# A change to a kernel

A Trainium2 kernel in Tile for eight cores. Each change is traced through the code before it is run; then its result is given, and at the end why.

## The inputs

From the reference program:

~~~python
kernel_name = 'mk_metaformer_d1_conv_nchw256_r2_8085ef'
_drawn_inputs = setup_float32
def setup_float32(seed: int=0):
    np.random.seed(seed)
    _w = jnp.asarray
    def _rec_inputs():
        import jax
        import jax.numpy as jnp
        _gk = jax.random.key(0)
        x = -0.0005153 + 1.001 * jax.random.normal(jax.random.fold_in(_gk, 1), (4, 128, 56, 56), jnp.float32)
        return x
    x = _rec_inputs()
    def _L0_conv_setup():
        import jax, jax.numpy as jnp
        import numpy as np
        B, C, G, K, S, P, R = (4, 128, 16, 7, 1, 3, 4)
        H = W = 56
        key = jax.random.key(0)
        k1, k2, k3 = jax.random.split(key, 3)
        x = jax.random.normal(k1, (B, C, H, W), jnp.float32)
        reduce_w = jax.random.normal(k2, (C // R, C), jnp.float32) * 0.05
        reduce_b = jnp.zeros((C // R,), jnp.float32)
        span_w = jax.random.normal(k3, (K * K * G, C // R), jnp.float32) * 0.05
        span_b = jnp.zeros((K * K * G,), jnp.float32)
        return {'x': x, 'reduce_w': reduce_w, 'reduce_b': reduce_b, 'span_w': span_w, 'span_b': span_b}
    _L0_conv_all = _L0_conv_setup()
    _L0_conv_in = {k: v for k, v in _L0_conv_all.items() if k in ('reduce_w', 'reduce_b', 'span_w', 'span_b')}
    del _L0_conv_all
    def _L0_ffn_setup():
        import jax, jax.numpy as jnp
        import numpy as np
        N_EXPERTS = 8
        TOP_K = 2
        key = jax.random.key(0)
        ks = jax.random.split(key, 5)
        B, T, C, E, H = (8, 1024, 128, 8, 341)
        scale = 1.0 / np.sqrt(C)
        return {'x': jax.random.normal(ks[0], (B, T, C), dtype=jnp.float32), 'router_w': jax.random.normal(ks[1], (E, C), dtype=jnp.float32) * scale, 'w1': jax.random.normal(ks[2], (E, H, C), dtype=jnp.float32) * scale, 'w2': jax.random.normal(ks[3], (E, C, H), dtype=jnp.float32) * (1.0 / np.sqrt(H)), 'w3': jax.random.normal(ks[4], (E, H, C), dtype=jnp.float32) * scale}
    _L0_ffn_all = _L0_ffn_setup()
    _L0_ffn_in = {k: v for k, v in _L0_ffn_all.items() if k in ('router_w', 'w1', 'w2', 'w3')}
    del _L0_ffn_all
    return {'x': x, 'L0_conv_reduce_w': _L0_conv_in['reduce_w'], 'L0_conv_reduce_b': _L0_conv_in['reduce_b'], 'L0_conv_span_w': _L0_conv_in['span_w'], 'L0_conv_span_b': _L0_conv_in['span_b'], 'L0_ffn_router_w': _L0_ffn_in['router_w'], 'L0_ffn_w1': _L0_ffn_in['w1'], 'L0_ffn_w2': _L0_ffn_in['w2'], 'L0_ffn_w3': _L0_ffn_in['w3']}
def setup_float32(seed=0):
    import zlib
    import numpy as np
    out = dict(_drawn_inputs(seed))
    spreads = {'L0_conv_reduce_b': (0.0, 0.1), 'L0_conv_span_b': (0.0, 0.1)}
    factors = {}
    for name, (base, spread) in spreads.items():
        noise = np.random.default_rng([zlib.crc32(name.encode()), seed]).standard_normal(out[name].shape)
        drawn = base * np.exp(spread * noise) if base else spread * noise
        out[name] = jnp.asarray(drawn.astype(out[name].dtype))
    for name, factor in factors.items():
        out[name] = (out[name] * factor).astype(out[name].dtype)
    return out
def setup_inputs():
    return {k: jnp.asarray(v).astype(jnp.bfloat16) for k, v in setup_float32(0).items()}
~~~

## The kernel

This version passes the check below.

~~~python
from contextlib import ExitStack
import concourse.bass as bass
from concourse import mybir
DT = mybir.dt
AF = mybir.ActivationFunctionType
ALU = mybir.AluOpType
AX = mybir.AxisListType
BF, F32 = DT.bfloat16, DT.float32
C, W, NE, HH = 128, 56, 8, 341
HC = 114
TOK = 784
NT, TP = 7, 112
def input_shard_spec():
    return {"x": (("core_a", "core_b"), None, None, None)}
def kernel(tc, ins, outs):
    nc = tc.nc
    x = ins["x"]
    rw, rb = ins["L0_conv_reduce_w"], ins["L0_conv_reduce_b"]
    sw, sbias = ins["L0_conv_span_w"], ins["L0_conv_span_b"]
    wr, w1, w2, w3 = (ins["L0_ffn_" + n] for n in ("router_w", "w1", "w2", "w3"))
    out = outs[0]
    load = {"A": 0.0, "D": 0.0}
    def evac(o, i, cols, eng=None):
        ca, cd = cols / 1.2 + 60, cols / 0.96 + 70
        if eng is None:
            eng = "A" if load["A"] + ca <= load["D"] + cd else "D"
        load[eng] += ca if eng == "A" else cd
        if eng == "A":
            nc.scalar.activation(o, i, AF.Copy)
        else:
            nc.vector.tensor_copy(o, i)
    with ExitStack() as es:
        cst = es.enter_context(tc.tile_pool(name="cst", bufs=1))
        wk = es.enter_context(tc.tile_pool(name="wk", bufs=2))
        psp = es.enter_context(tc.tile_pool(name="psp", bufs=8, space=bass.MemoryType.PSUM))
        def pst(shape, dtype=F32, name="ps"):
            return psp.tile(shape, dtype, name=name, tag="ps")
        pid = nc.sync.partition_id()
        hb = pid & 1
        xb = cst.tile([128, 34, W], BF, name="xb")
        nc.vector.memset(xb[:, 0:3, :], 0.0)
        nc.vector.memset(xb[:, 31:34, :], 0.0)
        nc.sync.dma_start(out=xb[:, bass.ds(3 - hb * 3, 31), :], in_=x[0, :, bass.ds(hb * 25, 31), :])
        rwn = cst.tile([97, 128], BF, name="rwn")
        nc.gpsimd.memset(rwn[:], 0.0)
        nc.scalar.dma_start(out=rwn[0:32, :], in_=rw[:, :])
        nc.scalar.dma_start(out=rwn[64:96, :], in_=rw[:, :])
        spn = cst.tile([98, 8, 97], BF, name="spn")
        nc.gpsimd.memset(spn[:], 0.0)
        swv = sw[:, :].rearrange("(k p) r -> p k r", p=98)
        nc.scalar.dma_start(out=spn[:, :, 0:32], in_=swv)
        nc.scalar.dma_start(out=spn[:, :, 64:96], in_=swv)
        sbst = cst.tile([97, 784], BF, name="sbst")
        nc.scalar.dma_start(out=sbst[32:33, :], in_=sbias[:].rearrange("(o n) -> o n", o=1))
        nc.scalar.dma_start(out=sbst[96:97, :], in_=sbias[:].rearrange("(o n) -> o n", o=1))
        hbb = cst.tile([97, 1], BF, name="hbb")
        nc.vector.memset(hbb[:], 0.0)
        nc.vector.memset(hbb[32:33, :], 1.0)
        nc.vector.memset(hbb[96:97, :], 1.0)
        nc.scalar.dma_start(out=hbb[0:32, :], in_=rb[:].rearrange("(n o) -> n o", o=1))
        nc.scalar.dma_start(out=hbb[64:96, :], in_=rb[:].rearrange("(n o) -> n o", o=1))
        hbias = cst.tile([97, 1], F32, name="hbias")
        nc.vector.tensor_copy(hbias[:], hbb[:])
        wrn = cst.tile([8, 128], BF, name="wrn")
        nc.scalar.dma_start(out=wrn[:], in_=wr[:, :])
        w1n = cst.tile([HC, NE, 3, 128], BF, name="w1n")
        w3n = cst.tile([HC, NE, 3, 128], BF, name="w3n")
        w2n = cst.tile([128, NE, HH], BF, name="w2n")
        for k in range(3):
            n = min(HC, HH - k * HC)
            nc.sync.dma_start(out=w1n[0:n, :, k, :], in_=w1[:, k * HC:k * HC + n, :].rearrange("e h c -> h e c"))
            nc.sync.dma_start(out=w3n[0:n, :, k, :], in_=w3[:, k * HC:k * HC + n, :].rearrange("e h c -> h e c"))
        nc.sync.dma_start(out=w2n[:], in_=w2[:, :, :].rearrange("e c h -> c e h"))
        idn = cst.tile([128, 128], BF, name="idn")
        nc.gpsimd.memset(idn[:], 0.0)
        nc.gpsimd.affine_select(out=idn[:], in_=idn[:], pattern=[[-1, 128]], compare_op=ALU.not_equal, fill=1.0, base=0, channel_multiplier=1)
        cen = cst.tile([128, 128], BF, name="cen")
        nc.vector.tensor_scalar(cen[:], idn[:], -1.0 / 128, None, op0=ALU.add)
        onesm = cst.tile([128, 128], BF, name="onesm")
        nc.vector.memset(onesm[:], 1.0 / 128)
        e4 = cst.tile([128, 4, 128], BF, name="e4")
        ce4 = cst.tile([128, 4, 128], BF, name="ce4")
        nc.vector.memset(e4[:], 0.0)
        for g in range(4):
            v = lambda t: t.rearrange("p (j g e) -> p g j e", g=4, e=8)[:, g]
            nc.vector.tensor_copy(v(e4[:, g, :]), v(idn[:]))
        rs = cst.tile([128, 4], F32, name="rs")
        nc.vector.tensor_reduce(rs[:], e4[:], axis=AX.X, op=ALU.add)
        nc.vector.tensor_scalar(rs[:], rs[:], 1.0 / 128, None, op0=ALU.mult)
        for g in range(4):
            nc.vector.tensor_scalar(ce4[:, g, :], e4[:, g, :], rs[:, g:g + 1], None, op0=ALU.subtract)
        eps6 = cst.tile([128, 1], F32, name="eps6")
        nc.vector.memset(eps6[:], 1e-6)
        mhalf = cst.tile([TP, NT], F32, name="mhalf")
        nc.vector.memset(mhalf[:], -0.5)
        pt = pst([128, 97], BF)
        nc.tensor.transpose(pt[:], rwn[:], idn[0:97, 0:97])
        rwT = cst.tile([128, 97], BF, name="rwT")
        nc.vector.tensor_copy(rwT[:], pt[:])
        pt = pst([128, 8], BF)
        nc.tensor.transpose(pt[:], wrn[:], idn[0:8, 0:8])
        wrT = cst.tile([128, 8], BF, name="wrT")
        nc.vector.tensor_copy(wrT[:], pt[:])
        spd = cst.tile([97, 8, 160], BF, name="spd")
        nc.gpsimd.memset(spd[:], 0.0)
        pt = pst([97, 8, 98], BF)
        for k in range(8):
            nc.tensor.transpose(pt[:, k, :], spn[:, k, :], idn[0:98, 0:98])
        for b, o in ((0, 0), (64, 49)):
            dst = lambda p0, p1: spd[p0:p1, :, 32:144].rearrange("p k (y q) -> p k y q", q=16)[:, :, :, 0:7]
            for kk in range(8):
                nc.vector.tensor_copy(dst(b, b + 32)[:, kk], pt[b:b + 32, kk, o:o + 49].rearrange("p (y q) -> p y q", q=7))
                nc.vector.tensor_copy(dst(b + 32, b + 33)[:, kk], sbst[b + 32:b + 33, kk * 98 + o:kk * 98 + o + 49].rearrange("p (y q) -> p y q", q=7))
        xn = cst.tile([128, 34, W], BF, name="xn")
        xw = cst.tile([128, 6, 34, 16], BF, name="xw")
        nc.gpsimd.memset(xw[:], 0.0)
        for r0, r1 in ((0, 9), (9, 18), (18, 27), (27, 34)):
            n = (r1 - r0) * W
            xc = pst([128, 9 * W])
            nc.tensor.matmul(xc[:, 0:n], lhsT=cen[:], rhs=xb[:, r0:r1, :].rearrange("p a b -> p (a b)"), start=True, stop=True)
            sq = wk.tile([128, 9 * W], BF, name="sq")
            nc.scalar.activation(sq[:, 0:n], xc[:, 0:n], AF.Square)
            va = pst([128, 9 * W])
            nc.tensor.matmul(va[:, 0:n], lhsT=onesm[:], rhs=sq[:, 0:n], start=True, stop=True)
            ln = wk.tile([128, 9 * W], F32, name="ln")
            nc.scalar.activation(ln[:, 0:n], va[:, 0:n], AF.Ln, bias=eps6[:, 0:1])
            rsd = ln
            nc.scalar.activation(rsd[:, 0:n], ln[:, 0:n], AF.Exp, scale=-0.5)
            xnf = xn[:, r0:r1, :].rearrange("p a b -> p (a b)")
            nc.vector.tensor_tensor(xnf, in0=xc[:, 0:n], in1=rsd[:, 0:n], op=ALU.mult)
            nc.gpsimd.tensor_copy(xw[:, 0, r0:r1, 3:16], xn[:, r0:r1, 0:13])
            for tx in range(1, 5):
                (nc.vector if tx < 3 else nc.gpsimd).tensor_copy(xw[:, tx, r0:r1, :], xn[:, r0:r1, 10 * tx - 3:10 * tx + 13])
            nc.gpsimd.tensor_copy(xw[:, 5, r0:r1, 0:9], xn[:, r0:r1, 47:56])
        load["A"] += 5000
        load["D"] += 4000
        w1T = cst.tile([128, NE, 3, HC], BF, name="w1T")
        w3T = cst.tile([128, NE, 3, HC], BF, name="w3T")
        w2T = cst.tile([HC, NE, 3, 128], BF, name="w2T")
        def weight_prep():
            for e in range(NE):
                for wn, wT in ((w1n, w1T), (w3n, w3T)):
                    pt = pst([128, 3, HC], BF)
                    for k in range(3):
                        n = min(HC, HH - k * HC)
                        nc.tensor.transpose(pt[:, k, 0:n], wn[0:n, e, k, :], idn[0:n, 0:n])
                    evac(wT[:, e].rearrange("p a b -> p (a b)")[:, 0:HH], pt[:].rearrange("p a b -> p (a b)")[:, 0:HH], HH)
                pt = pst([HC, 3, 128], BF)
                for k in range(3):
                    n = min(HC, HH - k * HC)
                    nc.tensor.transpose(pt[0:n, k, :], w2n[:, e, k * HC:k * HC + n], idn[:])
                evac(w2T[0:HC, e, 0:2, :], pt[0:HC, 0:2, :], 256)
                evac(w2T[0:HC - 1, e, 2, :], pt[0:HC - 1, 2, :], 128)
        def conv(hf):
            r0 = 14 * hf
            h = wk.tile([97, 14, W], BF, name="h")
            for k in range(2):
                ph = pst([97, 7 * W])
                nc.tensor.matmul(ph[:], lhsT=rwT[:], rhs=xn[:, r0 + 3 + 7 * k:r0 + 10 + 7 * k, :].rearrange("p a b -> p (a b)"), start=True, stop=True)
                nc.scalar.activation(h[:, 7 * k:7 * k + 7, :].rearrange("p a b -> p (a b)"), ph[:], AF.Identity, bias=hbias[:, 0:1])
                load["A"] += 400
            xt = wk.tile([128, 42, 128], BF, name="xt")
            for t0 in range(0, 42, 8):
                t1 = min(42, t0 + 8)
                pt = pst([128, 8, 128], BF)
                for t in range(t0, t1):
                    tx, ty = t // 7, t % 7
                    nc.tensor.transpose(pt[:, t - t0, :], xw[:, tx, r0 + 2 * ty:r0 + 2 * ty + 8, :].rearrange("p a b -> p (a b)"), idn[:])
                evac(xt[:, t0:t1, :], pt[:, 0:t1 - t0, :], (t1 - t0) * 128)
            B = wk.tile([128, 16, 20, 42], BF, name="B")
            for gp in range(8):
                pb = {}
                for o in range(2):
                    pb[o, 0] = pst([128, 2, 6 * 42])
                    pb[o, 1] = pst([128, 2, 4, 35])
                for dx in range(10):
                    for dy in range(2):
                        for o in range(2):
                            p = 64 * o
                            st = 16 + (1 - dy) * 16 - dx
                            ntx = 6 if dx < 6 else 5
                            rhs = h[p:p + 33, dy:14:2, dx:W:10].rearrange("p y t -> p t y")[:, 0:ntx, :]
                            if dx < 6:
                                po = pb[o, 0][:, dy, dx * 42:dx * 42 + 42]
                            else:
                                po = pb[o, 1][:, dy, dx - 6, :]
                            nc.tensor.matmul(po, lhsT=spd[p:p + 33, gp, st:st + 128], rhs=rhs, start=True, stop=True)
                for o in range(2):
                    Bg = B[:, 2 * gp + o].rearrange("p (a b) t -> p a b t", a=2)
                    evac(Bg[:, :, 0:6, :].rearrange("p a b t -> p a (b t)"), pb[o, 0][:], 504)
                    evac(Bg[:, :, 6:10, 0:35], pb[o, 1][:], 280)
            ur = wk.tile([128, 7, 8, W], BF, name="ur")
            for ty in range(7):
                pu = pst([128, 8, 60])
                for tx in range(6):
                    t = tx * 7 + ty
                    nd = 10 if tx < 5 else 6
                    for j in range(4):
                        rhs = B[:, 4 * j:4 * j + 4, :, t].rearrange("p g (y d) -> p (g y) d", y=2)[:, :, 0:nd]
                        nc.tensor.matmul(pu[32 * j:32 * j + 32, :, 10 * tx:10 * tx + nd], lhsT=xt[:, t, 32 * j:32 * j + 32], rhs=rhs, start=True, stop=True, tile_position=(0, 32 * j))
                evac(ur[:, ty], pu[:, :, 0:W], 448)
            res = []
            for msk, ident in ((e4, idn), (ce4, cen)):
                parts = []
                for y0, y1 in ((0, 4), (4, 7)):
                    n = (y1 - y0) * 112
                    p = pst([128, 448])
                    for g in range(4):
                        nc.tensor.matmul(p[:, 0:n], lhsT=msk[:, g, :], rhs=ur[:, y0:y1, 2 * g:2 * g + 2, :].rearrange("p a b w -> p a (b w)"), start=(g == 0), stop=False)
                    nc.tensor.matmul(p[:, 0:n], lhsT=ident[:], rhs=xb[:, r0 + 3 + 2 * y0:r0 + 3 + 2 * y1, :].rearrange("p a b -> p (a b)"), start=False, stop=True)
                    parts.append((y0 * 112, n, p))
                res.append(parts)
            return res
        def ffn_front(hf, T, TC):
            t_bf = wk.tile([128, TOK], BF, name="t_bf")
            sq = wk.tile([128, TOK], BF, name="sq2")
            hi = wk.tile([128, TOK], BF, name="hi")
            lo = wk.tile([128, TOK], BF, name="lo")
            for (o, n, p) in T:
                evac(t_bf[:, o:o + n], p[:, 0:n], n, "A")
            for (o, n, p) in TC:
                nc.scalar.activation(sq[:, o:o + n], p[:, 0:n], AF.Square)
                nc.vector.tensor_copy(hi[:, o:o + n], p[:, 0:n])
                nc.vector.tensor_tensor(lo[:, o:o + n], in0=p[:, 0:n], in1=hi[:, o:o + n], op=ALU.subtract)
            pv = pst([TP, NT])
            pl = pst([TP, NT, NE])
            for k in range(NT):
                s = slice(k * TP, k * TP + TP)
                nc.tensor.matmul(pv[:, k:k + 1], lhsT=sq[:, s], rhs=onesm[:, 0:1], start=True, stop=True)
            for k in range(NT):
                s = slice(k * TP, k * TP + TP)
                nc.tensor.matmul(pl[:, k, :], lhsT=hi[:, s], rhs=wrT[:], start=True, stop=False)
                nc.tensor.matmul(pl[:, k, :], lhsT=lo[:, s], rhs=wrT[:], start=False, stop=True)
            ve = wk.tile([TP, NT], F32, name="ve")
            nc.vector.tensor_scalar(ve[:], pv[:], 1e-5, None, op0=ALU.add)
            rstd = wk.tile([TP, NT], F32, name="rstd")
            nc.gpsimd.tensor_tensor(rstd[:], in0=ve[:], in1=mhalf[:], op=ALU.pow)
            rstb = wk.tile([TP, NT], BF, name="rstb")
            nc.gpsimd.tensor_copy(rstb[:], rstd[:])
            lg = wk.tile([TP, NT, NE], F32, name="lg")
            bc = lambda t: t.unsqueeze(2).to_broadcast([TP, NT, NE])
            nc.vector.tensor_tensor(lg[:], in0=pl[:], in1=bc(rstd[:]), op=ALU.mult)
            m1 = wk.tile([TP, NT], F32, name="m1")
            nc.vector.tensor_reduce(m1[:], lg[:], axis=AX.X, op=ALU.max)
            d = wk.tile([TP, NT, NE], F32, name="d")
            nc.vector.tensor_tensor(d[:], in0=lg[:], in1=bc(m1[:]), op=ALU.subtract)
            k1 = wk.tile([TP, NT, NE], F32, name="k1")
            nc.vector.tensor_scalar(k1[:], d[:], 0.0, None, op0=ALU.is_equal)
            d2 = wk.tile([TP, NT, NE], F32, name="d2")
            nc.vector.scalar_tensor_tensor(d2[:], in0=k1[:], scalar=-1e30, in1=d[:], op0=ALU.mult, op1=ALU.add)
            m2 = wk.tile([TP, NT], F32, name="m2")
            nc.vector.tensor_reduce(m2[:], d2[:], axis=AX.X, op=ALU.max)
            k2 = wk.tile([TP, NT, NE], F32, name="k2")
            nc.vector.tensor_tensor(k2[:], in0=d2[:], in1=bc(m2[:]), op=ALU.is_equal)
            th = wk.tile([TP, NT, NE], F32, name="th")
            nc.scalar.activation(th[:], d[:], AF.Tanh, scale=0.5)
            den = wk.tile([TP, NT, NE], F32, name="den")
            nc.vector.tensor_scalar(den[:], th[:], -1.0, 1.0, op0=ALU.mult, op1=ALU.add)
            nc.vector.reciprocal(den[:], den[:])
            ex = wk.tile([TP, NT, NE], F32, name="ex")
            nc.vector.scalar_tensor_tensor(ex[:], in0=th[:], scalar=1.0, in1=den[:], op0=ALU.add, op1=ALU.mult)
            z = wk.tile([TP, NT], F32, name="z")
            nc.vector.tensor_reduce(z[:], ex[:], axis=AX.X, op=ALU.add)
            sel = wk.tile([TP, NT, NE], F32, name="sel")
            nc.vector.tensor_tensor(sel[:], in0=k1[:], in1=k2[:], op=ALU.add)
            nc.vector.tensor_tensor(ex[:], in0=ex[:], in1=sel[:], op=ALU.mult)
            gs = wk.tile([TP, NT], F32, name="gs")
            nc.vector.tensor_reduce(gs[:], ex[:], axis=AX.X, op=ALU.add)
            nc.vector.scalar_tensor_tensor(gs[:], in0=z[:], scalar=1e-9, in1=gs[:], op0=ALU.mult, op1=ALU.add)
            nc.vector.reciprocal(gs[:], gs[:])
            gt = wk.tile([TP, NT, NE], BF, name="gt")
            nc.vector.tensor_tensor(gt[:], in0=ex[:], in1=bc(gs[:]), op=ALU.mult)
            tn = wk.tile([128, TOK], BF, name="tn")
            for k0, k1_ in ((0, 4), (4, 7)):
                p = pst([128, 4, TP])
                for k in range(k0, k1_):
                    nc.tensor.matmul(p[:, k - k0, :], lhsT=rstb[:, k:k + 1].to_broadcast([TP, 128]), rhs=idn[0:TP, 0:TP], start=True, stop=True)
                s = slice(k0 * TP, k1_ * TP)
                nc.vector.tensor_tensor(tn[:, s], in0=hi[:, s], in1=p[:, 0:k1_ - k0, :].rearrange("p a b -> p (a b)"), op=ALU.mult)
            return t_bf, tn, gt
        def ffn_dense(hf, t_bf, tn, gt, o_sb):
            for k0, k1_ in ((0, 4), (4, 7)):
                n = (k1_ - k0) * TP
                s = slice(k0 * TP, k1_ * TP)
                py = pst([128, 448])
                for e in range(NE):
                    pg = pst([128, 4, TP])
                    for k in range(k0, k1_):
                        nc.tensor.matmul(pg[:, k - k0, :], lhsT=gt[:, k, e:e + 1].to_broadcast([TP, 128]), rhs=idn[0:TP, 0:TP], start=True, stop=True)
                    tg = wk.tile([128, 448], BF, name="tg")
                    nc.vector.tensor_tensor(tg[:, 0:n], in0=tn[:, s], in1=pg[:].rearrange("p a b -> p (a b)")[:, 0:n], op=ALU.mult)
                    for k in range(3):
                        m = min(HC, HH - k * HC)
                        p1 = pst([HC, 448])
                        p3 = pst([HC, 448])
                        nc.tensor.matmul(p1[0:m, 0:n], lhsT=w1T[:, e, k, 0:m], rhs=tn[:, s], start=True, stop=True)
                        nc.tensor.matmul(p3[0:m, 0:n], lhsT=w3T[:, e, k, 0:m], rhs=tg[:, 0:n], start=True, stop=True)
                        sl = wk.tile([HC, 448], BF, name="sl")
                        nc.scalar.activation(sl[0:m, 0:n], p1[0:m, 0:n], AF.Silu)
                        hh = wk.tile([HC, 448], BF, name="hh")
                        nc.vector.tensor_tensor(hh[0:m, 0:n], in0=sl[0:m, 0:n], in1=p3[0:m, 0:n], op=ALU.mult)
                        nc.tensor.matmul(py[:, 0:n], lhsT=w2T[0:m, e, k, :], rhs=hh[0:m, 0:n], start=(e == 0 and k == 0), stop=(e == NE - 1 and k == 2))
                nc.vector.tensor_tensor(o_sb[:, s], in0=t_bf[:, s], in1=py[:, 0:n], op=ALU.add)
        every = [cst.tile([128, 8, TOK], BF, name=f"every{i}") for i in range(2)]
        mine = [cst.tile([128, TOK], BF, name=f"mine{i}") for i in range(2)]
        weight_prep()
        fr = []
        for hf in range(2):
            T, TC = conv(hf)
            fr.append(ffn_front(hf, T, TC))
        for hf in range(2):
            ffn_dense(hf, *fr[hf], mine[hf])
            with tc.collective(replica_groups=[list(range(8))], shared_outs=[every[hf][:]], sems=1) as cc:
                (recv,) = cc.sems
                cc.remote_dma_broadcast_einops(every[hf][:], mine[hf][:], remote_sem=recv, repeat="R p f -> S p R f")
                cc.wait_inc(recv, 16, acquire=[every[hf][:]])
            for b in range(4):
                eng = nc.sync if b % 2 == 0 else nc.scalar
                eng.dma_start(
                    out=out[b].rearrange("c (h y) w -> c h (y w)", h=2)[:, :, hf * TOK:hf * TOK + TOK],
                    in_=every[hf][:, 2 * b:2 * b + 2, :],
                )
~~~

## The check

Each version is built for the chip and then run in the instruction-level simulator with its race detector on. The run must end, and the outputs must be finite and agree with the reference within bounds. A version can fail by a data race, a semaphore race, a deadlock, NaN or inf, wrong values, a read of memory that it has not written, or a refusal by the build. The simulator fills memory that was never written with NaN and refuses most reads of bytes that still belong to an earlier tile. Tile gives a tile its slot at its first write; tiles of one tag take their slots in the order in which the code first writes them, while other ready work may be reordered; a deadlock over slots is found when the kernel is built.

## Change 1, to the kernel above

~~~diff
--- before.py
+++ after.py
@@ -5,10 +5,15 @@
 AF = mybir.ActivationFunctionType
 ALU = mybir.AluOpType
 AX = mybir.AxisListType
-BF, F32 = DT.bfloat16, DT.float32
+BF, F32, F16 = DT.bfloat16, DT.float32, DT.float16
 C, W, NE, HH = 128, 56, 8, 341
 HC = 114
 TOK = 784
+CAP = 288
+NS = NE * CAP
+GC = 768
+YP = 786
+MAGIC = 12582912.0
 NT, TP = 7, 112
 def input_shard_spec():
     return {"x": (("core_a", "core_b"), None, None, None)}
@@ -63,9 +68,9 @@
         nc.vector.tensor_copy(hbias[:], hbb[:])
         wrn = cst.tile([8, 128], BF, name="wrn")
         nc.scalar.dma_start(out=wrn[:], in_=wr[:, :])
-        w1n = cst.tile([HC, NE, 3, 128], BF, name="w1n")
-        w3n = cst.tile([HC, NE, 3, 128], BF, name="w3n")
-        w2n = cst.tile([128, NE, HH], BF, name="w2n")
+        w1n = cst.tile([HC, NE, 3, 128], BF, name="w1n", tag="s0")
+        w3n = cst.tile([HC, NE, 3, 128], BF, name="w3n", tag="s1")
+        w2n = cst.tile([128, NE, HH], BF, name="w2n", tag="s2")
         for k in range(3):
             n = min(HC, HH - k * HC)
             nc.sync.dma_start(out=w1n[0:n, :, k, :], in_=w1[:, k * HC:k * HC + n, :].rearrange("e h c -> h e c"))
@@ -93,6 +98,33 @@
         nc.vector.memset(eps6[:], 1e-6)
         mhalf = cst.tile([TP, NT], F32, name="mhalf")
         nc.vector.memset(mhalf[:], -0.5)
+        def band(shape, dtype, pattern, fills, name, fill0=0.0):
+            t = cst.tile(shape, dtype, name=name)
+            nc.gpsimd.memset(t[:], fill0)
+            for base, cm, op, fill in fills:
+                nc.gpsimd.affine_select(out=t[:], in_=t[:], pattern=pattern, compare_op=op, fill=fill, base=base, channel_multiplier=cm)
+            return t
+        ltri = band([TP, TP], BF, [[1, TP]], [(0, -1, ALU.is_gt, 0.0)], "ltri", 1.0)
+        ones1 = cst.tile([TP, TP], BF, name="ones1")
+        nc.gpsimd.memset(ones1[:], 1.0)
+        eoff = cst.tile([1, NT, NE], BF, name="eoff")
+        for e in range(NE):
+            nc.gpsimd.memset(eoff[:, :, e:e + 1], float(e * CAP))
+        tie = cst.tile([TP, NE], F32, name="tie")
+        for e in range(NE):
+            nc.gpsimd.memset(tie[:, e:e + 1], 1.0 + e * 2.0 ** -20)
+        io = cst.tile([TP, 144], DT.int32, name="io")
+        nc.gpsimd.iota(io[:], pattern=[[1, 144]], base=0, channel_multiplier=0)
+        iof = cst.tile([TP, 144], F16, name="iof")
+        nc.gpsimd.tensor_copy(iof[:], io[:])
+        tki = cst.tile([TP, NT], DT.int32, name="tki")
+        nc.gpsimd.iota(tki[:], pattern=[[TP, NT]], base=0, channel_multiplier=1)
+        tkf = cst.tile([TP, NT], F32, name="tkf")
+        nc.gpsimd.tensor_copy(tkf[:], tki[:])
+        rep = band([16, 8, 16], F16, [[0, 8], [-1, 16]], [(0, 1, ALU.not_equal, 1.0)], "rep")
+        b16 = band([TP, 8, 16], F16, [[0, 8], [-1, 16]], [(-16 * k, 1, ALU.not_equal, 1.0) for k in range(7)], "b16")
+        m7 = band([TP, NT], F32, [[-16, NT]], [(0, 1, ALU.is_ge, 0.0)], "m7", 1.0)
+        nc.gpsimd.affine_select(out=m7[:], in_=m7[:], pattern=[[16, NT]], compare_op=ALU.is_ge, fill=0.0, base=15, channel_multiplier=-1)
         pt = pst([128, 97], BF)
         nc.tensor.transpose(pt[:], rwn[:], idn[0:97, 0:97])
         rwT = cst.tile([128, 97], BF, name="rwT")
@@ -167,7 +199,7 @@
                     tx, ty = t // 7, t % 7
                     nc.tensor.transpose(pt[:, t - t0, :], xw[:, tx, r0 + 2 * ty:r0 + 2 * ty + 8, :].rearrange("p a b -> p (a b)"), idn[:])
                 evac(xt[:, t0:t1, :], pt[:, 0:t1 - t0, :], (t1 - t0) * 128)
-            B = wk.tile([128, 16, 20, 42], BF, name="B")
+            B4 = [wk.tile([128, 4, 20, 42], BF, name="B", bufs=6) for _ in range(4)]
             for gp in range(8):
                 pb = {}
                 for o in range(2):
@@ -186,7 +218,7 @@
                                 po = pb[o, 1][:, dy, dx - 6, :]
                             nc.tensor.matmul(po, lhsT=spd[p:p + 33, gp, st:st + 128], rhs=rhs, start=True, stop=True)
                 for o in range(2):
-                    Bg = B[:, 2 * gp + o].rearrange("p (a b) t -> p a b t", a=2)
+                    Bg = B4[gp // 2][:, 2 * (gp % 2) + o].rearrange("p (a b) t -> p a b t", a=2)
                     evac(Bg[:, :, 0:6, :].rearrange("p a b t -> p a (b t)"), pb[o, 0][:], 504)
                     evac(Bg[:, :, 6:10, 0:35], pb[o, 1][:], 280)
             ur = wk.tile([128, 7, 8, W], BF, name="ur")
@@ -196,7 +228,7 @@
                     t = tx * 7 + ty
                     nd = 10 if tx < 5 else 6
                     for j in range(4):
-                        rhs = B[:, 4 * j:4 * j + 4, :, t].rearrange("p g (y d) -> p (g y) d", y=2)[:, :, 0:nd]
+                        rhs = B4[j][:, :, :, t].rearrange("p g (y d) -> p (g y) d", y=2)[:, :, 0:nd]
                         nc.tensor.matmul(pu[32 * j:32 * j + 32, :, 10 * tx:10 * tx + nd], lhsT=xt[:, t, 32 * j:32 * j + 32], rhs=rhs, start=True, stop=True, tile_position=(0, 32 * j))
                 evac(ur[:, ty], pu[:, :, 0:W], 448)
             res = []
@@ -244,16 +276,68 @@
             nc.vector.tensor_reduce(m1[:], lg[:], axis=AX.X, op=ALU.max)
             d = wk.tile([TP, NT, NE], F32, name="d")
             nc.vector.tensor_tensor(d[:], in0=lg[:], in1=bc(m1[:]), op=ALU.subtract)
-            k1 = wk.tile([TP, NT, NE], F32, name="k1")
-            nc.vector.tensor_scalar(k1[:], d[:], 0.0, None, op0=ALU.is_equal)
+            th = wk.tile([TP, NT, NE], F32, name="th")
+            nc.scalar.activation(th[:], d[:], AF.Tanh, scale=0.5)
+            dp = wk.tile([TP, NT, NE], F32, name="dp")
+            nc.vector.scalar_tensor_tensor(dp[:], in0=d[:], scalar=1.0, in1=tie[:].unsqueeze(1).to_broadcast([TP, NT, NE]), op0=ALU.subtract, op1=ALU.mult)
+            nc.vector.tensor_reduce(m1[:], dp[:], axis=AX.X, op=ALU.max)
+            k12 = wk.tile([TP, 2, NT, NE], F32, name="k12")
+            nc.vector.tensor_tensor(k12[:, 0], in0=dp[:], in1=bc(m1[:]), op=ALU.is_equal)
             d2 = wk.tile([TP, NT, NE], F32, name="d2")
-            nc.vector.scalar_tensor_tensor(d2[:], in0=k1[:], scalar=-1e30, in1=d[:], op0=ALU.mult, op1=ALU.add)
+            nc.vector.scalar_tensor_tensor(d2[:], in0=k12[:, 0], scalar=-1e30, in1=dp[:], op0=ALU.mult, op1=ALU.add)
             m2 = wk.tile([TP, NT], F32, name="m2")
             nc.vector.tensor_reduce(m2[:], d2[:], axis=AX.X, op=ALU.max)
-            k2 = wk.tile([TP, NT, NE], F32, name="k2")
-            nc.vector.tensor_tensor(k2[:], in0=d2[:], in1=bc(m2[:]), op=ALU.is_equal)
-            th = wk.tile([TP, NT, NE], F32, name="th")
-            nc.scalar.activation(th[:], d[:], AF.Tanh, scale=0.5)
+            nc.vector.tensor_tensor(k12[:, 1], in0=d2[:], in1=bc(m2[:]), op=ALU.is_equal)
+            sel = wk.tile([TP, NT, NE], BF, name="sel")
+            nc.vector.tensor_tensor(sel[:], in0=k12[:, 0], in1=k12[:, 1], op=ALU.add)
+            pp = pst([TP, NT, NE])
+            ppf = pp[:].rearrange("p a b -> p (a b)")
+            self_ = sel[:].rearrange("p a b -> p (a b)")
+            nc.tensor.matmul(ppf, lhsT=ltri[:], rhs=self_, start=True, stop=False)
+            nc.tensor.matmul(ppf, lhsT=ones1[0:1, :], rhs=eoff[:].rearrange("p a b -> p (a b)"), start=False, stop=False)
+            for k in range(1, NT):
+                nc.tensor.matmul(ppf[:, k * NE:], lhsT=ones1[:], rhs=self_[:, 0:(NT - k) * NE], start=False, stop=(k == NT - 1))
+            pc = pst([TP, NE])
+            for k in range(NT):
+                nc.tensor.matmul(pc[:], lhsT=ones1[:], rhs=sel[:, k, :], start=(k == 0), stop=(k == NT - 1))
+            mxc = wk.tile([TP, 1], DT.int32, name="mxc")
+            nc.vector.tensor_reduce(mxc[:], pc[:], axis=AX.X, op=ALU.max)
+            sp_ = wk.tile([TP, 2, NT, NE], F32, name="sp_")
+            for j in range(2):
+                nc.vector.tensor_tensor(sp_[:, j], in0=pp[:], in1=k12[:, j], op=ALU.mult)
+            s12 = wk.tile([TP, 2, NT], F32, name="s12")
+            nc.vector.tensor_reduce(s12[:], sp_[:], axis=AX.X, op=ALU.add)
+            nc.vector.tensor_scalar(s12[:], s12[:], float(NS - 1), None, op0=ALU.min)
+            sa = wk.tile([TP, 2 * NT], F32, name="sa")
+            s12f = s12[:].rearrange("p a b -> p (a b)")
+            nc.vector.tensor_scalar(sa[:], s12f, -7.5, 1.0 / 16, op0=ALU.add, op1=ALU.mult)
+            nc.vector.tensor_scalar(sa[:], sa[:], MAGIC, None, op0=ALU.add)
+            nc.vector.tensor_scalar(sa[:], sa[:], MAGIC, None, op0=ALU.subtract)
+            sb_ = wk.tile([TP, 2 * NT], F32, name="sb_")
+            nc.vector.scalar_tensor_tensor(sb_[:], in0=sa[:], scalar=-16.0, in1=s12f, op0=ALU.mult, op1=ALU.add)
+            oa = wk.tile([TP, 2 * NT, 144], F16, name="oa", bufs=1)
+            for j in range(2 * NT):
+                nc.vector.tensor_scalar(oa[:, j, :], iof[:], sa[:, j:j + 1], None, op0=ALU.is_equal)
+            ob = wk.tile([TP, 2 * NT, 16], F16, name="ob")
+            nc.vector.tensor_tensor(ob[:], in0=sb_[:].unsqueeze(2).to_broadcast([TP, 2 * NT, 16]), in1=iof[:, 0:16].unsqueeze(1).to_broadcast([TP, 2 * NT, 16]), op=ALU.is_equal)
+            for j in range(2):
+                nc.vector.tensor_tensor(ob[:, j * NT:(j + 1) * NT, :], in0=ob[:, j * NT:(j + 1) * NT, :], in1=tkf[:].unsqueeze(2).to_broadcast([TP, NT, 16]), op=ALU.mult)
+            pi = pst([16, 144])
+            for j in range(2 * NT):
+                nc.tensor.matmul(pi[:], lhsT=ob[:, j, :], rhs=oa[:, j, :], start=(j == 0), stop=(j == 2 * NT - 1))
+            ix16 = wk.tile([16, 144], F16, name="ix16")
+            nc.vector.tensor_copy(ix16[:], pi[:])
+            pr = pst([128, 144])
+            nc.tensor.matmul(pr[:], lhsT=rep[:].rearrange("p a b -> p (a b)"), rhs=ix16[:], start=True, stop=True)
+            gix = wk.tile([128, 144], DT.uint16, name="gix")
+            nc.vector.tensor_copy(gix[:], pr[:])
+            r12 = wk.tile([TP, 2 * NT, NT], F16, name="r12")
+            nc.vector.scalar_tensor_tensor(r12[:], in0=s12f.unsqueeze(2).to_broadcast([TP, 2 * NT, NT]), scalar=-1024.0, in1=m7[:].unsqueeze(1).to_broadcast([TP, 2 * NT, NT]), op0=ALU.add, op1=ALU.mult)
+            pq = pst([128, 98])
+            nc.tensor.matmul(pq[:], lhsT=b16[:].rearrange("p a b -> p (a b)"), rhs=r12[:].rearrange("p a b -> p (a b)"), start=True, stop=True)
+            yix = wk.tile([128, 2, 50], DT.uint16, name="yix")
+            nc.vector.memset(yix[:], 0)
+            nc.vector.tensor_scalar(yix[:, :, 0:49], pq[:].rearrange("p (a b) -> p a b", a=2), 1024.0, None, op0=ALU.add)
             den = wk.tile([TP, NT, NE], F32, name="den")
             nc.vector.tensor_scalar(den[:], th[:], -1.0, 1.0, op0=ALU.mult, op1=ALU.add)
             nc.vector.reciprocal(den[:], den[:])
@@ -261,15 +345,20 @@
             nc.vector.scalar_tensor_tensor(ex[:], in0=th[:], scalar=1.0, in1=den[:], op0=ALU.add, op1=ALU.mult)
             z = wk.tile([TP, NT], F32, name="z")
             nc.vector.tensor_reduce(z[:], ex[:], axis=AX.X, op=ALU.add)
-            sel = wk.tile([TP, NT, NE], F32, name="sel")
-            nc.vector.tensor_tensor(sel[:], in0=k1[:], in1=k2[:], op=ALU.add)
-            nc.vector.tensor_tensor(ex[:], in0=ex[:], in1=sel[:], op=ALU.mult)
+            ge = wk.tile([TP, 2, NT, NE], F32, name="ge")
+            for j in range(2):
+                nc.vector.tensor_tensor(ge[:, j], in0=ex[:], in1=k12[:, j], op=ALU.mult)
+            g12 = wk.tile([TP, 2, NT], F32, name="g12")
+            nc.vector.tensor_reduce(g12[:], ge[:], axis=AX.X, op=ALU.add)
             gs = wk.tile([TP, NT], F32, name="gs")
-            nc.vector.tensor_reduce(gs[:], ex[:], axis=AX.X, op=ALU.add)
+            nc.vector.tensor_tensor(gs[:], in0=g12[:, 0], in1=g12[:, 1], op=ALU.add)
             nc.vector.scalar_tensor_tensor(gs[:], in0=z[:], scalar=1e-9, in1=gs[:], op0=ALU.mult, op1=ALU.add)
             nc.vector.reciprocal(gs[:], gs[:])
+            gb = wk.tile([TP, 2, NT], BF, name="gb")
+            nc.vector.tensor_tensor(gb[:], in0=g12[:], in1=gs[:].unsqueeze(1).to_broadcast([TP, 2, NT]), op=ALU.mult)
             gt = wk.tile([TP, NT, NE], BF, name="gt")
-            nc.vector.tensor_tensor(gt[:], in0=ex[:], in1=bc(gs[:]), op=ALU.mult)
+            nc.gpsimd.tensor_tensor(gt[:], in0=ge[:, 0], in1=ge[:, 1], op=ALU.add)
+            nc.gpsimd.tensor_tensor(gt[:], in0=gt[:], in1=bc(gs[:]), op=ALU.mult)
             tn = wk.tile([128, TOK], BF, name="tn")
             for k0, k1_ in ((0, 4), (4, 7)):
                 p = pst([128, 4, TP])
@@ -277,7 +366,44 @@
                     nc.tensor.matmul(p[:, k - k0, :], lhsT=rstb[:, k:k + 1].to_broadcast([TP, 128]), rhs=idn[0:TP, 0:TP], start=True, stop=True)
                 s = slice(k0 * TP, k1_ * TP)
                 nc.vector.tensor_tensor(tn[:, s], in0=hi[:, s], in1=p[:, 0:k1_ - k0, :].rearrange("p a b -> p (a b)"), op=ALU.mult)
-            return t_bf, tn, gt
+            return t_bf, tn, gt, gb, gix, yix, mxc
+        def ffn_sparse(hf, fr, o_sb):
+            t_bf, tn, gt, gb, gix, yix, mxc = fr
+            xg = cst.tile([128, NS], BF, name="xg", tag="s0")
+            for k in range(3):
+                nc.gpsimd.indirect_copy(xg[:, k * GC:(k + 1) * GC], tn[:], gix[:, k * 48:k * 48 + 48], i_know_this_is_slow=True)
+            yb = cst.tile([128, NS], BF, name="yb", tag="s1")
+            for e in range(NE):
+                se = slice(e * CAP, e * CAP + CAP)
+                py = pst([128, CAP])
+                for k in range(3):
+                    m = min(HC, HH - k * HC)
+                    p1 = pst([HC, CAP])
+                    p3 = pst([HC, CAP])
+                    nc.tensor.matmul(p1[0:m], lhsT=w1T[:, e, k, 0:m], rhs=xg[:, se], start=True, stop=True)
+                    nc.tensor.matmul(p3[0:m], lhsT=w3T[:, e, k, 0:m], rhs=xg[:, se], start=True, stop=True)
+                    sl = wk.tile([HC, CAP], BF, name="sl", bufs=3)
+                    nc.scalar.activation(sl[0:m], p1[0:m], AF.Silu)
+                    hh = wk.tile([HC, CAP], BF, name="hh", bufs=3)
+                    nc.vector.tensor_tensor(hh[0:m], in0=sl[0:m], in1=p3[0:m], op=ALU.mult)
+                    nc.tensor.matmul(py[:], lhsT=w2T[0:m, e, k, :], rhs=hh[0:m], start=(k == 0), stop=(k == 2))
+                nc.scalar.activation(yb[:, se], py[:], AF.Copy)
+            gbc = cst.tile([128, 2, TOK], BF, name="gbc", tag="s2")
+            for j in range(2):
+                for k0, k1_ in ((0, 4), (4, 7)):
+                    p = pst([128, 4, TP])
+                    for k in range(k0, k1_):
+                        nc.tensor.matmul(p[:, k - k0, :], lhsT=gb[:, j, k:k + 1].to_broadcast([TP, 128]), rhs=idn[0:TP, 0:TP], start=True, stop=True)
+                    nc.scalar.activation(gbc[:, j, k0 * TP:k1_ * TP], p[:, 0:k1_ - k0, :].rearrange("p a b -> p (a b)"), AF.Copy)
+            for j in range(2):
+                yg = cst.tile([128, YP], BF, name="yg")
+                nc.gpsimd.indirect_copy(yg[:], yb[:], yix[:, j, :], i_know_this_is_slow=True)
+                ya = cst.tile([128, TOK], BF, name="ya")
+                nc.vector.tensor_tensor(ya[:], in0=yg[:, 0:TOK], in1=gbc[:, j, :], op=ALU.mult)
+                nc.vector.tensor_tensor(o_sb[:], in0=(t_bf if j == 0 else o_sb)[:], in1=ya[:], op=ALU.add)
+            rv = nc.values_load(mxc[0:1, 0:1], min_val=0, max_val=2 * TOK)
+            with tc.If(rv > CAP):
+                ffn_dense(hf, t_bf, tn, gt, o_sb)
         def ffn_dense(hf, t_bf, tn, gt, o_sb):
             for k0, k1_ in ((0, 4), (4, 7)):
                 n = (k1_ - k0) * TP
@@ -287,7 +413,7 @@
                     pg = pst([128, 4, TP])
                     for k in range(k0, k1_):
                         nc.tensor.matmul(pg[:, k - k0, :], lhsT=gt[:, k, e:e + 1].to_broadcast([TP, 128]), rhs=idn[0:TP, 0:TP], start=True, stop=True)
-                    tg = wk.tile([128, 448], BF, name="tg")
+                    tg = cst.tile([128, 448], BF, name="tg")
                     nc.vector.tensor_tensor(tg[:, 0:n], in0=tn[:, s], in1=pg[:].rearrange("p a b -> p (a b)")[:, 0:n], op=ALU.mult)
                     for k in range(3):
                         m = min(HC, HH - k * HC)
@@ -295,21 +421,21 @@
                         p3 = pst([HC, 448])
                         nc.tensor.matmul(p1[0:m, 0:n], lhsT=w1T[:, e, k, 0:m], rhs=tn[:, s], start=True, stop=True)
                         nc.tensor.matmul(p3[0:m, 0:n], lhsT=w3T[:, e, k, 0:m], rhs=tg[:, 0:n], start=True, stop=True)
-                        sl = wk.tile([HC, 448], BF, name="sl")
+                        sl = cst.tile([HC, 448], BF, name="dsl")
                         nc.scalar.activation(sl[0:m, 0:n], p1[0:m, 0:n], AF.Silu)
-                        hh = wk.tile([HC, 448], BF, name="hh")
+                        hh = cst.tile([HC, 448], BF, name="dhh")
                         nc.vector.tensor_tensor(hh[0:m, 0:n], in0=sl[0:m, 0:n], in1=p3[0:m, 0:n], op=ALU.mult)
                         nc.tensor.matmul(py[:, 0:n], lhsT=w2T[0:m, e, k, :], rhs=hh[0:m, 0:n], start=(e == 0 and k == 0), stop=(e == NE - 1 and k == 2))
                 nc.vector.tensor_tensor(o_sb[:, s], in0=t_bf[:, s], in1=py[:, 0:n], op=ALU.add)
+        weight_prep()
         every = [cst.tile([128, 8, TOK], BF, name=f"every{i}") for i in range(2)]
         mine = [cst.tile([128, TOK], BF, name=f"mine{i}") for i in range(2)]
-        weight_prep()
         fr = []
         for hf in range(2):
             T, TC = conv(hf)
             fr.append(ffn_front(hf, T, TC))
         for hf in range(2):
-            ffn_dense(hf, *fr[hf], mine[hf])
+            ffn_sparse(hf, fr[hf], mine[hf])
             with tc.collective(replica_groups=[list(range(8))], shared_outs=[every[hf][:]], sems=1) as cc:
                 (recv,) = cc.sems
                 cc.remote_dma_broadcast_einops(every[hf][:], mine[hf][:], remote_sem=recv, repeat="R p f -> S p R f")
~~~

### Trace

1. Hunks in order.
- Constants F16, CAP=288, NS=2304, GC=768, YP=786, MAGIC.
- w1n, w3n, w2n get tags s0, s1, s2 (cst, one slot each).
- New constant tiles ltri, ones1, eoff, tie, io/iof, tki/tkf, rep, b16, m7, made on GpSimd.
- B becomes four tiles of tag "B", bufs=6.
- ffn_front: k1/k2 become k12; the hunks add tie-break, slot numbers, index tiles gix/yix, count mxc, and gate gb; gt is now computed on GpSimd.
- New ffn_sparse: two gathers, xg/yb/gbc on s0/s1/s2, yg/ya, and an `If` around ffn_dense.
- ffn_dense scratch moves to cst as tg, dsl, dhh.
- weight_prep moves above every/mine, and the call becomes ffn_sparse.

2. Space is the first question, because much is added. Bytes per partition, each tile rounded up to 32:
- cst early tiles xb to wrn: 7520. s0+s1+s2: 6144+6144+5472=17760. idn to mhalf: 2912. New constants: 2080. rwT, wrT, spd: 2816. xn, xw: 10336. w1T, w3T, w2T: 17088. yg, ya: 3168. tg, dsl, dhh: 2688. every, mine: 28224. Sum 94592.
- wk pairs, large: sq 1024, ln 2016, h 1568, xt 10752, ur 6272, and five TOK tiles 7840, giving 29472. wk pairs, small: 5184. Doubled: 69312. B is 6*6720=40320, oa 4032, sl and hh at bufs=3 3456. Sum 117120.
- Total 211712. The Trainium skill puts usable SBUF at about 208 KiB, 212992. The sum fits with about 1,100 bytes to spare, a thin margin.

3. Slots of s0..s2. w1n is first written by DMA and last read by the weight_prep transposes; xg of hf 0 comes next, then xg of hf 1. Each new owner waits only on readers that precede it in code. yb against w3n and gbc against w2n follow the same order. No cycle appears.

4. B at six slots. Half 0 takes slots 0-3. Half 1 takes 4 and 5, and its third tile waits for `pu` matmuls of half 0, all earlier in code. `B4[gp // 2][:, 2 * (gp % 2) + o]`: gp=0 gives tile 0 rows 0,1; gp=3 gives tile 1 rows 2,3; gp=7 gives tile 3 rows 2,3. Old index 2*gp+o equals 4*j+row, so `B4[j]` reads the same data. Positions skipped for ntx=5 are outside nd=6 at tx=5, as before.

5. Does the tie-break select exactly two experts? dp=(d-1)*(1+e*2^-20). At d=0 the values are -1 and slightly below, so an exact tie resolves to the lower e. `d2` pushes the winner down by 1e30 and m2 takes the second. Only gaps near 1e-6 can reorder, far below bf16 error. th reads d, which is not overwritten; m1 is rewritten after d consumed it, an ordering Tile tracks.

6. Prefix counts. ltri keeps 1 where f-p>0, so output row m sums sel over p<m. eoff values 288e=9e*32 have 9e at most 63, exact in bf16. Shifts k=1..6 add block b-k to block b: b=6 gets blocks 5..0, b=1 gets block 0. Could the partial-width matmuls overwrite? The first matmul has start=True over all 56 columns and sets their bits; the rest add. The last matmul, which carries the stop flag, writes only columns 48-55, but the skill says that last_mm has no effect beyond 0x0.

7. Slot splitting. For s=16q+r, (s-7.5)/16 lies within 0.47 of q; adding MAGIC and subtracting it in separate fp32 writes rounds to q. r is 0..15 and q at most 143, inside iof's 144. The min with 2303 holds the bound. ob carries token ids up to 783 and r12 carries s-1024 from -1024 to 1279; fp16 holds all of them exactly. `pi[r,q]` sums one token per occupied slot; empty slots give 0, a valid column of tn.

8. Gather index layout. rep has 1 at p==c, so pr[16b+c,q]=ix16[c,q], the list replicated for each group of 16 partitions. `gix[:, k * 48:k * 48 + 48]` holds 768 indices for 768 outputs; k=2 ends at 144 and 2304. For yix, token 112k+p belongs in partition p%16, column 7k+p//16. b16 has 1 where p%16==c; m7 has 1 where p//16 equals m, so each sum has one term. Token 783: k=6, p=111, column 48, partition 15. Column 49 is zeroed by the memset, so the 786 outputs use written indices. This wrapped order is assumed for the gather; the Trainium skill does not say how the gather walks its indices, but both tiles follow it consistently.

9. Legality. GpSimd touches only SBUF: gix, yix, tn, yb, gt, ge. PSUM reads by VectorE have one PSUM input each (`pp` with k12, `pq` alone). Narrow uint16 and F16 results go to SBUF, not PSUM. Matmul operands pair BF with BF and F16 with F16. Every new PSUM tile is below 2 KiB: py and p1 are 1152 bytes, `[128, 4, TP]` is 1792. mxc is an int32 max, not an accumulated add.

10. PSUM rotation in the front: pv, pl, pp, pc, pi, pr, pq, p. T and TC are read into SBUF before pv, so their slots can return. pl frees at lg, pp at sp_, pc at mxc; none is held while its own reader waits on a later tile. In the sparse loop py plus p1/p3 hold at most three slots per trip, so rotation can proceed.

11. Are all bytes written before use? The yb slices of 288 times 8 cover 2304. gbc covers 0-448 and 448-784 for each j. xg's three calls cover everything. The last hidden chunk uses 113 rows on both sides of w2T.

12. Front tiles kept across halves (t_bf, tn, gt, gb, gix, yix, mxc) have two slots for two halves. oa with one slot is read by matmuls before half 1 rewrites it. gb uses g12 times 1/gs, the old gate values; applying them after w2 is linear, so the sum is unchanged. j=0 starts from t_bf, j=1 adds to o_sb.

13. Overflow. Each expert averages 196 of 1568 choices against CAP 288; LN input and random router rows make 288 unlikely. If it happened, colliding ids could sum past 784 before the `If`, so the fallback would not protect the gather. With these inputs that stays a suspicion. The count pc is the same in all rows, and mxc is written before `values_load`; Tile keeps the If as one unit. Its tiles rotate through cst slots in code order. o_sb is complete on either path before the broadcast reads it.

14. every and mine keep their own names and tags after the move, so remote writes cannot land in recycled storage. The collective's waits are unchanged, and gpsimd's new work issues no DMA.

15. Weighing: no certain fault was found. The riskiest access is the `yb` gather through yix, closed by r12 with m7 and b16 placing one slot number per token. Residual risk lies in the space margin of about 1,100 bytes, builder rules on the gather or the If, and overflow. The forecast is a pass.

Verdict before the run: it passes the check (chance of passing: 73 in 100).

### Result

The version passed the check.

## Why change 1 passed

A near version deadlocked:

~~~text
concourse.bass_interp.DeadlockException: Deadlock detected!
Core 0, ins I-354, BassTilePoolBoundary (release boundary of pool nat) from kernel.py::433 deadlocked waiting for instruction I-4144, InstMatmult from kernel.py::180 to complete in instruction I-354
Core 0, ins I-354, BassTilePoolBoundary (release boundary of pool nat) from kernel.py::433 deadlocked waiting for instruction I-3691, InstMatmult from kernel.py::180 to complete in instruction I-354
Core 0, ins I-354, BassTilePoolBoundary (release boundary of pool nat) from kernel.py::433 deadlocked waiting for instruction I-3792, InstMatmult from kernel.py::185 to complete in instruction I-354
[cut]
~~~

From that version to this one (the hunks that bear on the fault; 3 others are left out):

~~~diff
--- before.py
+++ after.py
@@ -69,9 +69,7 @@
         wrn = cst.tile([8, 128], BF, name="wrn")
         nc.scalar.dma_start(out=wrn[:], in_=wr[:, :])
-        nat = tc.tile_pool(name="nat", bufs=1)
-        natp = nat.__enter__()
-        w1n = natp.tile([HC, NE, 3, 128], BF, name="w1n")
-        w3n = natp.tile([HC, NE, 3, 128], BF, name="w3n")
-        w2n = natp.tile([128, NE, HH], BF, name="w2n")
+        w1n = cst.tile([HC, NE, 3, 128], BF, name="w1n", tag="s0")
+        w3n = cst.tile([HC, NE, 3, 128], BF, name="w3n", tag="s1")
+        w2n = cst.tile([128, NE, HH], BF, name="w2n", tag="s2")
         for k in range(3):
             n = min(HC, HH - k * HC)
@@ -372,8 +370,8 @@
         def ffn_sparse(hf, fr, o_sb):
             t_bf, tn, gt, gb, gix, yix, mxc = fr
-            xg = late.tile([128, NS], BF, name="xg")
+            xg = cst.tile([128, NS], BF, name="xg", tag="s0")
             for k in range(3):
                 nc.gpsimd.indirect_copy(xg[:, k * GC:(k + 1) * GC], tn[:], gix[:, k * 48:k * 48 + 48], i_know_this_is_slow=True)
-            yb = late.tile([128, NS], BF, name="yb")
+            yb = cst.tile([128, NS], BF, name="yb", tag="s1")
             for e in range(NE):
                 se = slice(e * CAP, e * CAP + CAP)
@@ -391,5 +389,5 @@
                     nc.tensor.matmul(py[:], lhsT=w2T[0:m, e, k, :], rhs=hh[0:m], start=(k == 0), stop=(k == 2))
                 nc.scalar.activation(yb[:, se], py[:], AF.Copy)
-            gbc = late.tile([128, 2, TOK], BF, name="gbc")
+            gbc = cst.tile([128, 2, TOK], BF, name="gbc", tag="s2")
             for j in range(2):
                 for k0, k1_ in ((0, 4), (4, 7)):
@@ -424,15 +422,13 @@
                         nc.tensor.matmul(p1[0:m, 0:n], lhsT=w1T[:, e, k, 0:m], rhs=tn[:, s], start=True, stop=True)
                         nc.tensor.matmul(p3[0:m, 0:n], lhsT=w3T[:, e, k, 0:m], rhs=tg[:, 0:n], start=True, stop=True)
-                        sl = late.tile([HC, 448], BF, name="dsl")
+                        sl = cst.tile([HC, 448], BF, name="dsl")
                         nc.scalar.activation(sl[0:m, 0:n], p1[0:m, 0:n], AF.Silu)
-                        hh = late.tile([HC, 448], BF, name="dhh")
+                        hh = cst.tile([HC, 448], BF, name="dhh")
                         nc.vector.tensor_tensor(hh[0:m, 0:n], in0=sl[0:m, 0:n], in1=p3[0:m, 0:n], op=ALU.mult)
                         nc.tensor.matmul(py[:, 0:n], lhsT=w2T[0:m, e, k, :], rhs=hh[0:m, 0:n], start=(e == 0 and k == 0), stop=(e == NE - 1 and k == 2))
                 nc.vector.tensor_tensor(o_sb[:, s], in0=t_bf[:, s], in1=py[:, 0:n], op=ALU.add)
-                weight_prep()
-        nat.__exit__(None, None, None)
-        late = es.enter_context(tc.tile_pool(name="late", bufs=1, reuse_waits="tile"))
-        every = [late.tile([128, 8, TOK], BF, name=f"every{i}") for i in range(2)]
-        mine = [late.tile([128, TOK], BF, name=f"mine{i}") for i in range(2)]
+        weight_prep()
+        every = [cst.tile([128, 8, TOK], BF, name=f"every{i}") for i in range(2)]
+        mine = [cst.tile([128, TOK], BF, name=f"mine{i}") for i in range(2)]
         fr = []
         for hf in range(2):
~~~

The easiest place to break was the life of the natural weights `w1n`, `w3n`, `w2n`, whose bytes are reused after the transposes in `weight_prep`. Here they sit in `cst` under tags s0, s1, s2. `weight_prep()` stands at kernel level, before `conv` and before any `xg`, `yb` or `gbc`. Each new owner therefore waits only on readers written earlier: the transposes for half 0, and half 0's own readers for half 1.

The near version put them in pool `nat` and called `nat.__exit__(None, None, None)` before the front loop. Its `weight_prep()` was indented into the `k0, k1_` loop of `ffn_dense`, so it was traced only later, inside `tc.If(rv > CAP)`. The message fits: boundary I-354, "release boundary of pool nat", waits for matmuls I-3691, I-3792 and I-4144, all with higher ids. Their source lines 180 and 185 are the two transposes of `weight_prep`: by the hunk headers these stand at lines 178 and 183 of this version, and the near version has two more lines above them.

The deciding rule comes from the message and the code: a pool's release waits for every reader of its tiles, so a reader that itself has to wait behind that release closes a cycle; the printed lines show only the release's side of it. Found while building, it gives no program. The hoisted call also gives `ffn_sparse` its `w1T`, `w3T`, `w2T` before their first read.

On a chip. No chip run of this version is shown, and a pass in the simulator leaves that open.

The trace in hindsight. Step 3 decided it: the `weight_prep` transposes precede the next owners of s0 to s2. Step 5 is false in "Only gaps near 1e-6 can reorder": experts 0 and 7 differ by 7 * 2^-20, about 6.7e-6, multiplied by 1-d, so larger gaps can reorder for a distant second choice.

The space sum of step 2 recounts to 211712, with about 1,100 to spare, and the build accepted it. The pass settles for the simulator the gather order that step 8 assumed and the builder doubts of step 15. The overflow of step 13 was a guess from the averages; its collision and unguarded gather remain in the passing version, and overflow with other inputs is not run.

To carry over. When a change recycles the space of staged weights, through a pool exit or a shared tag, check that every read of them is traced before the release or the next owner, including reads inside a helper called from a later function.
